# Start-up phase of the graph attention kernel: weight-splitting counters kept per part, first adjacency slabs of two ring slots loaded in stripes, and the Pool and Vector start-up work reordered

A Trainium2 kernel in raw Bass, reviewed for correctness before it was run.

## The reference

~~~python
import numpy as np
import jax
import jax.numpy as jnp
def _softmax(x, axis=-1):
    return jax.nn.softmax(x, axis=axis)
def _gelu(x):
    return jax.nn.gelu(x, approximate=True)
def _silu(x):
    return jax.nn.silu(x)
def _sigmoid(x):
    return jax.nn.sigmoid(x)
def _layernorm(x, axis=-1, eps=1e-05):
    m = jnp.mean(x, axis=axis, keepdims=True)
    v = jnp.var(x, axis=axis, keepdims=True)
    return (x - m) / jnp.sqrt(v + eps)
def _scatter_add(tgt, idx, src, axis=0):
    return tgt.at[idx].add(src)
def _segment_sum(src, seg, n):
    return jax.ops.segment_sum(src, seg, n)
kernel_name = 'mk_adj_resnorm_d1_adj_r2_22cf1c'
def setup_inputs(seed: int=0):
    np.random.seed(seed)
    _w = jnp.asarray
    def _rec_inputs():
        import jax
        import jax.numpy as jnp
        _gk = jax.random.key(seed)
        x = -0.0005207 + 1.001 * jax.random.normal(jax.random.fold_in(_gk, 1), (8192, 128), jnp.float32)
        _w = (1.0 + jnp.arange(8192, dtype=jnp.float32)) ** (-0.5)
        _w = _w / _w.mean()
        _pij = jnp.clip(0.00195312 * _w[:, None] * _w[None, :], 0.0, 1.0)
        _a = jax.random.uniform(jax.random.fold_in(_gk, 2), (8192, 8192)) < _pij
        adj = _a.astype(jnp.int32)
        return (x, adj)
    x, adj = _rec_inputs()
    def _L0_gnn_setup():
        import jax, jax.numpy as jnp
        import numpy as np
        N = 4096
        D_IN = 128
        D_OUT = 128
        NEG_INF = -9000000000000000.0
        key = jax.random.key(seed)
        k1, k2, k3, k4 = jax.random.split(key, 4)
        node_features = jax.random.normal(k1, (N, D_IN), dtype=jnp.float32)
        adjacency_matrix = jax.random.randint(k2, (N, N), 0, 2, dtype=jnp.int32)
        W = jax.random.normal(k3, (D_OUT, D_IN), dtype=jnp.float32) / np.sqrt(D_IN)
        b_W = jnp.zeros((D_OUT,), dtype=jnp.float32)
        a_vec = jax.random.normal(k4, (2 * D_OUT,), dtype=jnp.float32) / np.sqrt(2 * D_OUT)
        b_a = jnp.zeros((1,), dtype=jnp.float32)
        return {'node_features': node_features, 'adjacency_matrix': adjacency_matrix, 'W': W, 'b_W': b_W, 'a_vec': a_vec, 'b_a': b_a}
    _L0_gnn_all = _L0_gnn_setup()
    _L0_gnn_in = {k: v for k, v in _L0_gnn_all.items() if k in ('W', 'b_W', 'a_vec', 'b_a')}
    del _L0_gnn_all
    return {'x': x, 'adj': adj, 'L0_gnn_W': _L0_gnn_in['W'], 'L0_gnn_b_W': _L0_gnn_in['b_W'], 'L0_gnn_a_vec': _L0_gnn_in['a_vec'], 'L0_gnn_b_a': _L0_gnn_in['b_a']}
def reference(x, adj, L0_gnn_W, L0_gnn_b_W, L0_gnn_a_vec, L0_gnn_b_a):
    import jax
    import jax.numpy as jnp
    def _L0_gnn_ref(node_features, adjacency_matrix, W, b_W, a_vec, b_a):
        import jax, jax.numpy as jnp
        import numpy as np
        N = 4096
        D_IN = 128
        D_OUT = 128
        NEG_INF = -9000000000000000.0
        h = node_features @ W.T + b_W
        a1, a2 = (a_vec[:D_OUT], a_vec[D_OUT:])
        e = (h @ a1)[:, None] + (h @ a2)[None, :] + b_a[0]
        e = jnp.where(e > 0, e, 0.2 * e)
        scores = jnp.where(adjacency_matrix > 0, e, jnp.float32(NEG_INF))
        attention = jax.nn.softmax(scores, axis=1)
        h_prime = attention @ h
        return h_prime
    x = _layernorm(x + _L0_gnn_ref(x, adj, L0_gnn_W, L0_gnn_b_W, L0_gnn_a_vec, L0_gnn_b_a), axis=-1)
    return x
_drawn_inputs = setup_inputs
def setup_inputs(seed=0):
    import zlib
    import numpy as np
    out = dict(_drawn_inputs(seed))
    spreads = {'L0_gnn_b_W': (0.0, 0.1)}
    factors = {}
    for name, (base, spread) in spreads.items():
        noise = np.random.default_rng([zlib.crc32(name.encode()), seed]).standard_normal(out[name].shape)
        drawn = base * np.exp(spread * noise) if base else spread * noise
        out[name] = jnp.asarray(drawn.astype(out[name].dtype))
    for name, factor in factors.items():
        out[name] = (out[name] * factor).astype(out[name].dtype)
    return out
~~~

## The kernel before

This version passed the check below.

~~~python
import concourse.bass as bass
from concourse import mybir
from concourse.alu_op_type import AluOpType as ALU
from contextlib import ExitStack
P = 128
F32, F16, U8, U32, I8 = (mybir.dt.float32, mybir.dt.float16, mybir.dt.uint8, mybir.dt.uint32, mybir.dt.int8)
I32, F8 = mybir.dt.int32, mybir.dt.float8e4
ACT = mybir.ActivationFunctionType
AX = mybir.AxisListType
RMAX = bass.bass_isa.ReduceOp.max
D = 128
Q = 4
SLOPE = 0.2
EARLY = 14
X_LOADS = 4
GROUP = 8
HEAD = 2
TAIL = 2
EPS = 1e-5
EDGE = 0x78
POS, NEG = 0x38, 0x40
NEG_SCALE = 0.5
WORD = 0x01010101
W_TOP = 2.0 ** 15
TINY = 1e-30
POOL_STEPS = 5
TAIL_STEPS = 2
def gat_kernel(nc, x, adj, w_in, b_w, a_vec, b_a, out, s_lin):
    N = x.shape[0]
    QC = N // Q
    NB = QC // P
    KT = NB * 4
    BLOCKS = N // P
    PAIRS = BLOCKS // 2
    SLAB = 2
    SLABS = 2
    SC = SLAB * QC
    SW = SC // 4
    RING = 4
    DA = D + 1
    DS = D + 2
    MV = 2 * DA
    ctx = ExitStack()
    with ctx:
        def sb(name, shape, dt):
            return ctx.enter_context(nc.sbuf_tensor(name, shape, dt))
        def sem(name):
            return ctx.enter_context(nc.semaphore(name))
        adj_ring = sb("adj_ring", [P, RING, SC], I32)
        mask_words = sb("mask_words", [P, KT * P], U32)
        turned = sb("turned", [P, 2, SW], U32)
        w_parts = sb("w_parts", [P, KT, 2, MV], F16)
        s2_row = sb("s2_row", [P, QC], F32)
        edge = sb("edge", [P, 2, SC], U8)
        sign = sb("sign", [P, 2, SC], I8)
        scaled = sb("scaled", [P, 2, MV], F32)
        both = sb("both", [P, 2, MV], F32)
        num = sb("num", [P, 2, D], F32)
        x_blk = sb("x_blk", [P, 2, D], F32)
        y_blk = sb("y_blk", [P, 2, D], F32)
        o_blk = sb("o_blk", [P, 2, D], F32)
        h_mean = sb("h_mean", [P, D], F32)
        den = sb("den", [P, 2, 4], F32)
        rest = sb("rest", [P, 2, D], F32)
        minus_half = sb("minus_half", [P, 1], F32)
        stats = sb("stats", [P, 2, 6], F32)
        mv = sb("mv", [P, 2, 4], F32)
        s1_stripe = sb("s1_stripe", [P, N // 32], F32)
        u_row = sb("u_row", [P, 8, BLOCKS], F32)
        a_col = sb("a_col", [P, 2], F32)
        bw_col = sb("bw_col", [P, 1], F32)
        ba_sb = sb("ba_sb", [1, 1], F32)
        ones = sb("ones", [P, P], F32)
        v_col = sb("v_col", [P, 6, KT], F32)
        tops = sb("tops", [P, 20], F32)
        top_all = sb("top_all", [P, 8], F32)
        psum = ctx.enter_context(nc.psum_tensor("psum", [P, 8, 512], F32))
        early = sign[:, :, :].bitcast(F32).rearrange("p u n -> p (u n)")
        sizes = [0, D, DS, DS, DS, 2 * KT, N // P, N // 32, P, P]
        starts = [sum(sizes[:n + 1]) for n in range(len(sizes))]
        w_sb, wt, bias_row, bias_all, s_col, s1_lin, s1_rep, s1_blk, ident = (early[:, a:b] for a, b in zip(starts, starts[1:]))
        bias_row, s1_blk = bias_row[0:1], s1_blk[0:BLOCKS]
        s_col = s_col.rearrange("p (w t) -> p w t", w=2)
        s1_lin = s1_lin.rearrange("p (h i) -> p h i", h=2)
        s1_rep = s1_rep.rearrange("p (h q i) -> p h q i", h=2, q=Q)
        masks = mask_words[:, :].rearrange("p (u m b s i) -> p u m b s i", u=2, m=2, b=NB, s=4)
        masks8 = mask_words[:, :].bitcast(F8).rearrange("p (u m n) -> p u m n", u=2, m=2)
        x_all = adj_ring[:, 2:4, :].bitcast(F32).rearrange("p u n -> p (u n)").rearrange("p (b k d) -> p b k d", b=NB, k=4)
        wide = mask_words[:, KT * P // 2:].bitcast(F32).rearrange("p (m u t d) -> p m u t d", m=2, u=2, d=D)
        hs = x_all.rearrange("p b k d -> p (b k) d")
        xt = adj_ring[:, 1, :].bitcast(F32).rearrange("p (u n) -> p u n", u=SC // 512)
        edge32 = edge[:, :, :].bitcast(U32)
        sign32 = sign[:, :, :].bitcast(U32)
        acc = lambda u, m: psum[:, 2 * u + m, 0:MV]
        ps_xt = lambda g: psum[:, g % 2, :]
        ps_h = lambda g: psum[:, 2 + 2 * (g % 2):4 + 2 * (g % 2), :].rearrange("p a (b n) -> p (a b) n", b=2)
        ps_small = psum[:, 6, :]
        ps_mean = psum[:, 7, 0:D]
        adj_in = [sem(f"adj_in{r}") for r in range(RING)]
        x_in, wts_in, x_blk_in, out_done = [sem(f"x_in{c}") for c in range(X_LOADS)], sem("wts_in"), [sem(f"x_blk_in{u}") for u in range(2)], [sem(f"out_done{u}") for u in range(2)]
        s_out, s2_row_in, s1_lin_in = sem("s_out"), sem("s2_row_in"), sem("s1_lin_in")
        consts, ident0 = sem("consts"), sem("ident0")
        pool_step, den_done, rest_done, rden_done = sem("pool_step"), sem("den_done"), sem("rest_done"), sem("rden_done")
        wt_ps, wt_sb, bias_ps, bias_sb = sem("wt_ps"), sem("wt_sb"), sem("bias_ps"), sem("bias_sb")
        xt_ps, xt_sb, h_ps, h_sb, s_sb = sem("xt_ps"), sem("xt_sb"), sem("h_ps"), sem("h_sb"), sem("s_sb")
        vchain, top_red, aug_hi, aug_lo, mean_ps, mean_sb = sem("vchain"), sem("top_red"), sem("aug_hi"), sem("aug_lo"), sem("mean_ps"), sem("mean_sb")
        v_arg, v_exp, v_scaled, wide_done, w_hi, w_lo = sem("v_arg"), sem("v_exp"), sem("v_scaled"), [sem(f"wide_done{m}") for m in range(3)], [sem(f"w_hi{m}") for m in range(2)], sem("w_lo")
        s1_spread, s1_ps, s1_set, u_arg, u_exp, u_set = sem("s1_spread"), sem("s1_ps"), sem("s1_set"), sem("u_arg"), sem("u_exp"), sem("u_set")
        edge_done, sign_done, code_done, turn_done, mask_done = sem("edge_done"), sem("sign_done"), sem("code_done"), sem("turn_done"), sem("mask_done")
        acc_done, scaled_done, both_done, num_done, y_done, norm_done = (sem(n) for n in ("acc_done", "scaled_done", "both_done", "num_done", "y_done", "norm_done"))
        h_top, tail = sem("h_top"), sem("tail")
        carried = {e: sem(f"carried_{n}") for n, e in (("pool", nc.gpsimd.engine), ("pe", nc.tensor.engine), ("dve", nc.vector.engine))}
        block = ctx.enter_context(nc.Block())
        x_tiles = x.rearrange("(q b c k) d -> q c b (k d)", q=Q, b=NB, c=32)
        adj_rows = adj.rearrange("(r s i) (q n) -> q i r s n", s=SLAB, i=32, q=Q)
        s_tiles = s_lin.rearrange("w (q b c k) -> w q c b k", q=Q, b=NB, c=32)
        def quad(q):
            return slice(32 * q, 32 * q + 32)
        groups = KT // GROUP
        def part(g, m, lo):
            return w_parts[:, g * GROUP:(g + 1) * GROUP, m, lo * DA:lo * DA + D]
        def at_least(eng, semaphore, value, first):
            if not first or value > 0:
                eng.wait_ge(semaphore, value)
        def carry(eng):
            eng.sem_inc(carried[eng.engine], 1)
        @block.sync
        def _(sp):
            def slab_in(pair, i, first):
                slab = pair * 4 + i
                if not first:
                    sp.wait_ge(edge_done, slab - RING + 1)
                for q in range(Q):
                    sp.dma_start(adj_ring[quad(q), i, :].rearrange("p (s n) -> p s n", s=SLAB),
                                 adj_rows[q, :, bass.ds(slab, 1), :, :].rearrange("i r s n -> i (r s) n")).then_inc(adj_in[i], 16)
            for c in range(X_LOADS):
                part = slice(c * NB // X_LOADS, (c + 1) * NB // X_LOADS)
                for q in range(Q):
                    sp.dma_start(x_all[quad(q), part].rearrange("p b k d -> p b (k d)"), x_tiles[q, :, part]).then_inc(x_in[c], 16)
            slab_in(0, 0, True)
            sp.wait_ge(h_sb, NB)
            sp.wait_ge(s_sb, NB)
            for w in range(2):
                for q in range(Q):
                    sp.dma_start(s_tiles[w, q], s_col[quad(q), w, :].rearrange("p (b k) -> p b k", k=4)).then_inc(s_out, 16)
            sp.wait_ge(s_out, 2 * Q * 16)
            for q in range(Q):
                sp.dma_start(s2_row[quad(q), :], s_lin[1:2, q * QC:(q + 1) * QC].to_broadcast([32, QC])).then_inc(s2_row_in, 16)
            sp.dma_start(s1_lin[:], s_lin[0].rearrange("(h s i) -> s h i", h=2, i=32)).then_inc(s1_lin_in, 16)
            sp.dma_start(s1_blk[:], s_lin[0].rearrange("(n p) -> n p", p=P)).then_inc(s1_lin_in, 16)
            slab_in(0, 1, True)
            for i in range(2):
                sp.wait_ge(w_lo, (i + 1) * groups)
                sp.wait_ge(mean_ps, i + 1)
                slab_in(0, 2 + i, True)
            with sp.Fori(1, PAIRS) as pair:
                for i in range(4):
                    slab_in(pair, i, False)
        @block.gpsimd
        def _(pool):
            nc.gpsimd.memset(ident[:], 0.0).then_inc(ident0, 1)
            nc.gpsimd.memset(ones[:], 1.0).then_inc(consts, 1)
            nc.gpsimd.memset(minus_half[:], -0.5).then_inc(consts, 1)
            pool.wait_ge(ident0, 1)
            nc.gpsimd.affine_select(out=ident[:], in_=ident[:], compare_op=ALU.not_equal, fill=1.0, base=0,
                                    pattern=[[-1, P]], channel_multiplier=1).then_inc(consts, 1)
            pool.wait_ge(vchain, 3)
            nc.gpsimd.partition_all_reduce(top_all[:, 0:3], tops[:, 0:3], P, RMAX).then_inc(top_red, 1)
            pool.wait_ge(v_scaled, 2)
            for g in range(groups):
                for m in ((1, 0) if g >= groups - TAIL else (1,)):
                    if g >= 2:
                        pool.wait_ge(w_lo, 2 * (g - 1))
                    for t in range(GROUP):
                        last = nc.gpsimd.tensor_scalar(wide[:, m, g % 2, t, :], hs[:, g * GROUP + t, :],
                                                       v_col[:, 4 + m, g * GROUP + t:g * GROUP + t + 1], 1.0, ALU.mult, ALU.mult)
                    last.then_inc(wide_done[m or 2], 1)
            pool.wait_ge(mean_sb, 1)
            def sums(pair, u):
                blk = pair * 2 + u
                def step(ins, n):
                    ins.then_inc(pool_step, 1)
                    pool.wait_ge(pool_step, blk * POOL_STEPS + n)
                    carry(pool)
                pool.wait_ge(both_done, blk + 1)
                step(nc.gpsimd.tensor_tensor(den[:, u, 0:1], both[:, u, D:DA], both[:, u, MV - 1:MV], ALU.add), 1)
                nc.gpsimd.tensor_scalar(den[:, u, 1:2], den[:, u, 0:1], TINY, top_all[:, 4:5], ALU.max, ALU.mult).then_inc(den_done, 1)
                step(nc.gpsimd.tensor_scalar(den[:, u, 2:3], den[:, u, 0:1], 0.0, None, ALU.is_equal), 2)
                nc.gpsimd.tensor_tensor(num[:, u, :], both[:, u, 0:D], both[:, u, DA:MV - 1], ALU.add).then_inc(num_done, 1)
                step(nc.gpsimd.tensor_scalar(rest[:, u, :], h_mean[:], den[:, u, 2:3], 1.0, ALU.mult, ALU.mult), 3)
                pool.wait_ge(x_blk_in[u], (pair + 1) * 16)
                nc.gpsimd.tensor_tensor(rest[:, u, :], rest[:, u, :], x_blk[:, u, :], ALU.add).then_inc(rest_done, 1)
            def norm(pair, u):
                blk = pair * 2 + u
                def step(ins, n):
                    ins.then_inc(pool_step, 1)
                    pool.wait_ge(pool_step, blk * POOL_STEPS + n)
                    carry(pool)
                pool.wait_ge(y_done, blk + 2)
                carry(pool)
                step(nc.gpsimd.tensor_scalar(mv[:, u, 2:3], mv[:, u, 1:2], EPS, 1.0, ALU.add, ALU.mult), 4)
                step(nc.gpsimd.tensor_tensor(mv[:, u, 3:4], mv[:, u, 2:3], minus_half[:], ALU.pow), 5)
                nc.gpsimd.tensor_scalar(o_blk[:, u, :], y_blk[:, u, :], mv[:, u, 0:1], mv[:, u, 3:4],
                                        ALU.subtract, ALU.mult).then_inc(norm_done, 1)
            def store(pair, u):
                blk = pair * 2 + u
                pool.wait_ge(norm_done, blk + 1)
                pool.dma_start(out[bass.ds(blk * P, P), :], o_blk[:, u, :]).then_inc(out_done[u], 16)
            def both_blocks(pair, first):
                for u in range(2):
                    sums(pair, u)
                    if not first:
                        pool.wait_ge(out_done[u], pair * 16)
                    norm(pair, u)
                    store(pair, u)
            both_blocks(0, True)
            with pool.Fori(1, PAIRS) as pair:
                both_blocks(pair, False)
            for u in range(2):
                pool.wait_ge(out_done[u], PAIRS * 16)
        @block.scalar
        def _(act):
            act.dma_start(w_sb[:], w_in).then_inc(wts_in, 16)
            act.dma_start(a_col[:], a_vec.rearrange("(c o) -> o c", c=2), allow_slow_non_contiguous=True).then_inc(wts_in, 16)
            act.dma_start(bw_col[:], b_w.rearrange("(o c) -> o c", c=1), allow_slow_non_contiguous=True).then_inc(wts_in, 16)
            act.dma_start(bias_row[0:1, 0:D], b_w.rearrange("(c o) -> c o", c=1)).then_inc(wts_in, 16)
            act.dma_start(ba_sb[:], b_a.rearrange("(c o) -> c o", c=1)).then_inc(wts_in, 16)
            for g in range(NB):
                act.wait_ge(xt_ps, g + 1)
                if g >= 2:
                    act.wait_ge(h_ps, g - 1)
                nc.scalar.copy(xt[:, g % 2, :], ps_xt(g)).then_inc(xt_sb, 1)
            act.wait_ge(v_arg, 1)
            nc.scalar.activation(v_col[:, 2, :], v_col[:, 0, :], ACT.Exp).then_inc(v_exp, 1)
            nc.scalar.activation(v_col[:, 3, :], v_col[:, 0, :], ACT.Exp, scale=SLOPE).then_inc(v_exp, 1)
            def high(some):
                for g in some:
                    if g >= 2:
                        act.wait_ge(w_lo, 2 * (g - 1))
                    for t in range(GROUP):
                        last = nc.scalar.mul(wide[:, 0, g % 2, t, :], hs[:, g * GROUP + t, :],
                                             v_col[:, 4, g * GROUP + t:g * GROUP + t + 1])
                    last.then_inc(wide_done[0], 1)
                    act.wait_ge(wide_done[0], g + 1)
                    nc.scalar.copy(part(g, 0, 0), wide[:, 0, g % 2]).then_inc(w_hi[0], 1)
            act.wait_ge(v_scaled, 2)
            high(range(0, HEAD))
            act.wait_ge(s2_row_in, Q * 16)
            act.wait_ge(s1_set, 1)
            def signs(blk, u, sl, first):
                slab = blk * SLABS + sl
                at_least(act, code_done, slab - 1, first)
                for s in range(SLAB):
                    col = slab * SLAB + s
                    nc.scalar.activation(sign[:, sl, s * QC:(s + 1) * QC], s2_row[:], ACT.Sign,
                                         bias=s1_stripe[:, bass.ds(col, 1)]).then_inc(sign_done, 1)
            def rows_of_block():
                act.wait_ge(mean_ps, 2)
                nc.scalar.mul(h_mean[:], ps_mean, 1.0 / N).then_inc(mean_sb, 1)
                act.wait_ge(u_arg, 1)
                nc.scalar.activation(u_row[:, 4:6, :], u_row[:, 2:4, :], ACT.Exp).then_inc(u_exp, 1)
            def scale(blk, u):
                act.wait_ge(acc_done, blk + 1)
                nc.scalar.mul(scaled[:, u, :], acc(u, 0), u_row[:, 4, bass.ds(blk, 1)]).then_inc(scaled_done, 1)
            def load_x(blk, u, first):
                if not first:
                    act.wait_ge(y_done, blk)
                act.dma_start(x_blk[:, u, :], x[bass.ds(blk * P, P), :]).then_inc(x_blk_in[u], 16)
            def iteration(pair):
                for u in range(2):
                    blk = pair * 2 + u
                    signs(blk, u, 0, False)
                    signs(blk, u, 1, False)
                    scale(blk - 2, u)
                    load_x(blk - 1, 1 - u, False)
            for u in range(2):
                signs(u, u, 0, True)
                signs(u, u, 1, True)
                if u == 0:
                    high(range(HEAD, groups - TAIL))
                    rows_of_block()
                else:
                    load_x(0, 0, True)
            with act.Fori(1, PAIRS) as pair:
                iteration(pair)
            load_x(BLOCKS - 1, 1, False)
            for u in range(2):
                scale(BLOCKS - 2 + u, u)
        @block.tensor
        def _(pe):
            pe.wait_ge(consts, 3)
            pe.wait_ge(wts_in, 5 * 16)
            nc.tensor.transpose(ps_small[:, 0:D], w_sb[:], ident[:]).then_inc(wt_ps, 1)
            nc.tensor.matmul(ps_mean[:, 0:2], w_sb[:], a_col[:], start=True, stop=True).then_inc(wt_ps, 1)
            nc.tensor.matmul(ps_mean[0:1, 64:66], bw_col[:], a_col[:], start=True, stop=True).then_inc(wt_ps, 1)
            pe.wait_ge(bias_sb, 1)
            pe.wait_ge(wt_sb, 3)
            nc.tensor.matmul(ps_small[:, 256:256 + DS], ones[0:1, :], bias_row[:], start=True, stop=True).then_inc(bias_ps, 1)
            def turn_x(g):
                if g % (NB // X_LOADS) == 0:
                    pe.wait_ge(x_in[g // (NB // X_LOADS)], Q * 16)
                if g >= 2:
                    pe.wait_ge(xt_sb, g - 1)
                for k in range(4):
                    last = nc.tensor.transpose(ps_xt(g)[:, k * P:(k + 1) * P], x_all[:, g, k, :], ident[:])
                last.then_inc(xt_ps, 1)
            turn_x(0)
            for g in range(NB):
                if g + 1 < NB:
                    turn_x(g + 1)
                pe.wait_ge(xt_sb, g + 1)
                if g >= 2:
                    pe.wait_ge(h_sb, g - 1)
                for k in range(4):
                    last = nc.tensor.matmul(ps_h(g)[:, k, 0:DS], xt[:, g % 2, k * P:(k + 1) * P], wt[:], start=True, stop=True)
                last.then_inc(h_ps, 1)
            pe.wait_ge(h_sb, NB)
            def mean_half(half):
                for t in range(half * KT // 2, (half + 1) * KT // 2):
                    last = nc.tensor.matmul(ps_mean, ones[:], hs[:, t, :], start=(t == 0), stop=(t == KT - 1))
                last.then_inc(mean_ps, 1)
            mean_half(0)
            pe.wait_ge(s1_spread, 1)
            for half in range(2):
                last = nc.tensor.transpose(ps_small[:, half * P:(half + 1) * P],
                                           s1_rep[:, half].rearrange("s q i -> s (q i)"), ident[:])
            nc.tensor.transpose(ps_small[:, 2 * P:2 * P + BLOCKS], s1_blk[:], ident[0:BLOCKS, 0:BLOCKS]).then_inc(s1_ps, 1)
            mean_half(1)
            def block_sums(pair, u, first):
                blk = pair * 2 + u
                if not first:
                    pe.wait_ge(both_done, blk - 1)
                pe.wait_ge(mask_done, 2 * SLABS * (blk + 1))
                if not first:
                    carry(pe)
                for t in range(KT):
                    b, k = divmod(t, 4)
                    if first and u == 0 and t % GROUP == 0:
                        pe.wait_ge(w_lo, 2 * (t // GROUP + 1))
                    for m in range(2):
                        o = b * 4 * P + k
                        last = nc.tensor.matmul(acc(u, m), masks8[:, u, m, o:o + 4 * (P - 1) + 1:4], w_parts[:, t, m, :],
                                                start=(t == 0), stop=(t == KT - 1))
                last.then_inc(acc_done, 1)
            for u in range(2):
                block_sums(0, u, True)
            with pe.Fori(1, PAIRS) as pair:
                for u in range(2):
                    block_sums(pair, u, False)
        @block.vector
        def _(dve):
            def edges(pair, u, sl):
                slot = u * SLABS + sl
                dve.wait_ge(adj_in[slot], (pair + 1) * Q * 16)
                nc.vector.tensor_scalar(edge[:, sl, :], adj_ring[:, slot, :], 0.0, float(EDGE), ALU.is_gt, ALU.mult).then_inc(edge_done, 1)
            dve.wait_ge(wt_ps, 3)
            nc.vector.tensor_copy(wt[:, 0:D], ps_small[:, 0:D]).then_inc(wt_sb, 1)
            nc.vector.tensor_copy(wt[:, D:DS], ps_mean[:, 0:2]).then_inc(wt_sb, 1)
            nc.vector.tensor_scalar(bias_row[0:1, D:D + 1], ps_mean[0:1, 64:65], ba_sb[0:1, 0:1], None, ALU.add).then_inc(bias_sb, 1)
            nc.vector.tensor_copy(bias_row[0:1, D + 1:DS], ps_mean[0:1, 65:66]).then_inc(wt_sb, 1)
            dve.wait_ge(bias_ps, 1)
            nc.vector.tensor_copy(bias_all[:], ps_small[:, 256:256 + DS]).then_inc(bias_sb, 1)
            dve.wait_ge(bias_sb, 2)
            for g in range(NB):
                if g == EARLY:
                    edges(0, 0, 0)
                dve.wait_ge(h_ps, g + 1)
                nc.vector.tensor_tensor(s_col[:, :, 4 * g:4 * g + 4].rearrange("p w t -> p t w"), ps_h(g)[:, :, D:DS],
                                        bias_all[:, D:DS].rearrange("p (a d) -> p a d", a=1).to_broadcast([P, 4, 2]), ALU.add).then_inc(s_sb, 1)
                nc.vector.tensor_tensor(hs[:, 4 * g:4 * g + 4, :], ps_h(g)[:, :, 0:D],
                                        bias_all[:, 0:D].rearrange("p (a d) -> p a d", a=1).to_broadcast([P, 4, D]), ALU.add).then_inc(h_sb, 1)
                if g >= 1:
                    dve.wait_ge(h_sb, g)
                    nc.vector.tensor_reduce(tops[:, 4 + g - 1:4 + g], hs[:, 4 * g - 4:4 * g, :], AX.XY, ALU.max,
                                            apply_absolute_value=True).then_inc(h_top, 1)
            dve.wait_ge(h_sb, NB)
            nc.vector.tensor_reduce(tops[:, 4 + NB - 1:4 + NB], hs[:, KT - 4:KT, :], AX.XY, ALU.max,
                                    apply_absolute_value=True).then_inc(h_top, 1)
            dve.wait_ge(s_sb, NB)
            nc.vector.tensor_reduce(tops[:, 0:1], s_col[:, 1, :], AX.X, ALU.max).then_inc(vchain, 1)
            nc.vector.tensor_reduce(tops[:, 1:2], s_col[:, 1, :], AX.X, ALU.min, negate=True).then_inc(vchain, 1)
            dve.wait_ge(h_top, NB)
            nc.vector.tensor_reduce(tops[:, 2:3], tops[:, 4:4 + NB], AX.X, ALU.max).then_inc(vchain, 1)
            dve.wait_ge(top_red, 1)
            nc.vector.tensor_scalar(v_col[:, 0, :], s_col[:, 1, :], top_all[:, 0:1], None, ALU.subtract).then_inc(v_arg, 1)
            nc.vector.tensor_scalar(top_all[:, 3:4], top_all[:, 2:3], TINY, None, ALU.max).then_inc(vchain, 1)
            dve.wait_ge(vchain, 4)
            nc.vector.reciprocal(top_all[:, 4:5], top_all[:, 3:4]).then_inc(vchain, 1)
            dve.wait_ge(vchain, 5)
            dve.wait_ge(v_exp, 2)
            for m in range(2):
                nc.vector.tensor_scalar(v_col[:, 4 + m, :], v_col[:, 2 + m, :], top_all[:, 4:5], W_TOP, ALU.mult, ALU.mult).then_inc(v_scaled, 1)
            for m in range(2):
                nc.vector.tensor_scalar(w_parts[:, :, m, D], v_col[:, 2 + m, :], W_TOP, None, ALU.mult).then_inc(aug_hi, 1)
            dve.wait_ge(aug_hi, 2)
            for m in range(2):
                nc.vector.scalar_tensor_tensor(w_parts[:, :, m, MV - 1], v_col[:, 2 + m, :], W_TOP, w_parts[:, :, m, D],
                                               ALU.mult, ALU.subtract).then_inc(aug_lo, 1)
            dve.wait_ge(v_scaled, 2)
            def low(some):
                for g in some:
                    for m in (1, 0):
                        if m == 1 or g >= groups - TAIL:
                            if m == 1:
                                dve.wait_ge(wide_done[1], g + 1)
                            else:
                                dve.wait_ge(wide_done[2], g + 1 - (groups - TAIL))
                            nc.vector.tensor_copy(part(g, m, 0), wide[:, m, g % 2]).then_inc(w_hi[m], 1)
                    for m in (1, 0):
                        dve.wait_ge(w_hi[m], g + 1)
                        nc.vector.tensor_tensor(part(g, m, 1), wide[:, m, g % 2], part(g, m, 0), ALU.subtract).then_inc(w_lo, 1)
            def row_factors():
                nc.vector.tensor_scalar(u_row[:, 0, :], ps_small[:, 2 * P:2 * P + BLOCKS], top_all[:, 0:1], None, ALU.add).then_inc(vchain, 1)
                dve.wait_ge(vchain, 6)
                nc.vector.scalar_tensor_tensor(u_row[:, 1, :], u_row[:, 0, :], SLOPE, u_row[:, 0, :], ALU.mult, ALU.max).then_inc(vchain, 1)
                dve.wait_ge(vchain, 7)
                nc.vector.tensor_tensor(u_row[:, 2, :], u_row[:, 0, :], u_row[:, 1, :], ALU.subtract).then_inc(vchain, 1)
                nc.vector.scalar_tensor_tensor(u_row[:, 3, :], u_row[:, 0, :], SLOPE, u_row[:, 1, :], ALU.mult, ALU.subtract).then_inc(vchain, 1)
                dve.wait_ge(vchain, 9)
                nc.vector.engine_nop().then_inc(u_arg, 1)
            def codes(pair, u, sl):
                slab = (pair * 2 + u) * SLABS + sl
                dve.wait_ge(sign_done, SLAB * (slab + 1))
                dve.wait_ge(edge_done, slab + 1)
                nc.vector.scalar_tensor_tensor(edge32[:, sl, :], sign32[:, sl, :], POS * WORD, edge32[:, sl, :],
                                               ALU.bitwise_xor, ALU.bitwise_and).then_inc(code_done, 1)
            def turns(pair, u, sl):
                slab = (pair * 2 + u) * SLABS + sl
                dve.wait_ge(code_done, slab + 1)
                nc.vector.transpose(turned[:, sl, :], edge32[:, sl, :]).then_inc(turn_done, 1)
            def split(pair, u, sl, m):
                slab = (pair * 2 + u) * SLABS + sl
                if m == 0:
                    dve.wait_ge(turn_done, slab + 1)
                src = turned[:, sl, :].rearrange("p (s b i) -> p b s i", s=SLAB, b=NB)
                nc.vector.tensor_scalar(masks[:, u, m, :, sl * SLAB:(sl + 1) * SLAB, :], src, (POS, NEG)[m] * WORD, None,
                                        ALU.bitwise_and).then_inc(mask_done, 1)
            def combine(blk, u):
                dve.wait_ge(scaled_done, blk + 1)
                nc.vector.scalar_tensor_tensor(both[:, u, :], acc(u, 1), u_row[:, 6, bass.ds(blk, 1)], scaled[:, u, :],
                                               ALU.mult, ALU.add).then_inc(both_done, 1)
            def over_den(blk, u):
                dve.wait_ge(den_done, blk + 1)
                nc.vector.reciprocal(den[:, u, 3:4], den[:, u, 1:2]).then_inc(rden_done, 1)
            def add_up(blk, u):
                dve.wait_ge(num_done, blk + 1)
                dve.wait_ge(rest_done, blk + 1)
                dve.wait_ge(rden_done, blk + 1)
                nc.vector.scalar_tensor_tensor(y_blk[:, u, :], num[:, u, :], den[:, u, 3:4], rest[:, u, :], ALU.mult, ALU.add).then_inc(tail, 1)
            def moments(blk, u):
                dve.wait_ge(tail, blk * TAIL_STEPS + 1)
                nc.vector.bn_stats(stats[:, u, :], y_blk[:, u, :]).then_inc(tail, 1)
                dve.wait_ge(tail, blk * TAIL_STEPS + 2)
                carry(dve)
                nc.vector.bn_aggr(mv[:, u, 0:2], stats[:, u, :]).then_inc(y_done, 1)
            def block_codes(pair, u):
                for stage in (edges, codes, turns):
                    for sl in range(SLABS):
                        stage(pair, u, sl)
            low(range(0, HEAD - 1))
            dve.wait_ge(s1_lin_in, 32)
            nc.vector.tensor_copy(s1_rep[:], s1_lin[:].rearrange("p h (a i) -> p h a i", a=1).to_broadcast([P, 2, Q, 32])).then_inc(s1_spread, 1)
            low(range(HEAD - 1, HEAD))
            dve.wait_ge(s1_ps, 1)
            nc.vector.tensor_copy(s1_stripe[:], ps_small[:, 0:2 * P]).then_inc(s1_set, 1)
            row_factors()
            edges(0, 0, 1)
            for stage in (codes, turns):
                for sl in range(SLABS):
                    stage(0, 0, sl)
            for sl in range(SLABS):
                for m in range(2):
                    split(0, 0, sl, m)
            low(range(HEAD, groups))
            dve.wait_ge(u_exp, 1)
            nc.vector.tensor_scalar(u_row[:, 6, :], u_row[:, 5, :], NEG_SCALE, None, ALU.mult).then_inc(u_set, 1)
            nc.vector.engine_nop().then_inc(y_done, 1)
            dve.wait_ge(u_set, 1)
            dve.wait_ge(mean_sb, 1)
            block_codes(0, 1)
            for sl in range(SLABS):
                for m in range(2):
                    split(0, 1, sl, m)
            with dve.Fori(1, PAIRS) as pair:
                for u in range(2):
                    before = pair * 2 + u - 2
                    block_codes(pair, u)
                    combine(before, u)
                    split(pair, u, 0, 0)
                    split(pair, u, 0, 1)
                    split(pair, u, 1, 0)
                    over_den(before, u)
                    split(pair, u, 1, 1)
                    add_up(before, u)
                    moments(before, u)
            for u in range(2):
                before = BLOCKS - 2 + u
                combine(before, u)
                over_den(before, u)
                add_up(before, u)
                moments(before, u)
_INS = ["x", "adj", "L0_gnn_W", "L0_gnn_b_W", "L0_gnn_a_vec", "L0_gnn_b_a"]
def kernel(**inputs):
    import numpy as _np
    import concourse.bacc as _bacc
    from concourse import mybir as _mybir
    from concourse.bass_utils import run_bass_kernel_spmd as _run
    nc = _bacc.Bacc("TRN2", target_bir_lowering=False, num_devices=1)
    arrays, args = {}, []
    for name in _INS:
        a = _np.ascontiguousarray(inputs[name])
        arrays[f"in_{name}"] = a
        args.append(nc.dram_tensor(f"in_{name}", a.shape, _mybir.dt.from_np(a.dtype), kind="ExternalInput").ap())
    n, d = inputs["x"].shape
    out = nc.dram_tensor("out_0", (n, d), _mybir.dt.float32, kind="ExternalOutput").ap()
    s_lin = nc.dram_tensor("s_lin", (2, n), _mybir.dt.float32, kind="Internal").ap()
    gat_kernel(nc, *args, out, s_lin)
    r = _run(nc, [arrays], core_ids=[0])
    return r.results[0]["out_0"]
~~~

## The change

The change shortens the start-up phase, in which the projected features in ring slots 2 and 3 are split into fp16 high and low weights before adjacency data can take their place. One counter per weight part replaces the shared `w_lo`, so the two parts can advance independently. Each half slot is refilled as soon as the feature groups under it are consumed. Pool makes all of its part-1 products before its two part-0 groups, and Vector interleaves the splitting with the edge, code and turn work of the first two blocks.

~~~diff
--- before.py
+++ after.py
@@ -103,9 +103,9 @@
         pool_step, den_done, rest_done, rden_done = sem("pool_step"), sem("den_done"), sem("rest_done"), sem("rden_done")
         wt_ps, wt_sb, bias_ps, bias_sb = sem("wt_ps"), sem("wt_sb"), sem("bias_ps"), sem("bias_sb")
         xt_ps, xt_sb, h_ps, h_sb, s_sb = sem("xt_ps"), sem("xt_sb"), sem("h_ps"), sem("h_sb"), sem("s_sb")
         vchain, top_red, aug_hi, aug_lo, mean_ps, mean_sb = sem("vchain"), sem("top_red"), sem("aug_hi"), sem("aug_lo"), sem("mean_ps"), sem("mean_sb")
-        v_arg, v_exp, v_scaled, wide_done, w_hi, w_lo = sem("v_arg"), sem("v_exp"), sem("v_scaled"), [sem(f"wide_done{m}") for m in range(3)], [sem(f"w_hi{m}") for m in range(2)], sem("w_lo")
+        v_arg, v_exp, v_scaled, wide_done, w_hi, w_lo = sem("v_arg"), sem("v_exp"), sem("v_scaled"), [sem(f"wide_done{m}") for m in range(3)], [sem(f"w_hi{m}") for m in range(2)], [sem(f"w_lo{m}") for m in range(2)]
         s1_spread, s1_ps, s1_set, u_arg, u_exp, u_set = sem("s1_spread"), sem("s1_ps"), sem("s1_set"), sem("u_arg"), sem("u_exp"), sem("u_set")
         edge_done, sign_done, code_done, turn_done, mask_done = sem("edge_done"), sem("sign_done"), sem("code_done"), sem("turn_done"), sem("mask_done")
         acc_done, scaled_done, both_done, num_done, y_done, norm_done = (sem(n) for n in ("acc_done", "scaled_done", "both_done", "num_done", "y_done", "norm_done"))
         h_top, tail = sem("h_top"), sem("tail")
@@ -125,8 +125,11 @@
         def carry(eng):
             eng.sem_inc(carried[eng.engine], 1)
         @block.sync
         def _(sp):
+            def stripe_in(i, s):
+                for q in range(Q):
+                    sp.dma_start(adj_ring[quad(q), i, s * QC:(s + 1) * QC], adj_rows[q, :, i, s, :]).then_inc(adj_in[i], 16)
             def slab_in(pair, i, first):
                 slab = pair * 4 + i
                 if not first:
                     sp.wait_ge(edge_done, slab - RING + 1)
@@ -149,11 +152,13 @@
             sp.dma_start(s1_lin[:], s_lin[0].rearrange("(h s i) -> s h i", h=2, i=32)).then_inc(s1_lin_in, 16)
             sp.dma_start(s1_blk[:], s_lin[0].rearrange("(n p) -> n p", p=P)).then_inc(s1_lin_in, 16)
             slab_in(0, 1, True)
             for i in range(2):
-                sp.wait_ge(w_lo, (i + 1) * groups)
                 sp.wait_ge(mean_ps, i + 1)
-                slab_in(0, 2 + i, True)
+                for s in range(SLAB):
+                    for m in range(2):
+                        sp.wait_ge(w_lo[m], (SLAB * i + s + 1) * groups // (2 * SLAB))
+                    stripe_in(2 + i, s)
             with sp.Fori(1, PAIRS) as pair:
                 for i in range(4):
                     slab_in(pair, i, False)
         @block.gpsimd
@@ -166,12 +171,12 @@
                                     pattern=[[-1, P]], channel_multiplier=1).then_inc(consts, 1)
             pool.wait_ge(vchain, 3)
             nc.gpsimd.partition_all_reduce(top_all[:, 0:3], tops[:, 0:3], P, RMAX).then_inc(top_red, 1)
             pool.wait_ge(v_scaled, 2)
-            for g in range(groups):
-                for m in ((1, 0) if g >= groups - TAIL else (1,)):
+            for m, some in ((1, range(groups)), (0, range(groups - TAIL, groups))):
+                for g in some:
                     if g >= 2:
-                        pool.wait_ge(w_lo, 2 * (g - 1))
+                        pool.wait_ge(w_lo[m], g - 1)
                     for t in range(GROUP):
                         last = nc.gpsimd.tensor_scalar(wide[:, m, g % 2, t, :], hs[:, g * GROUP + t, :],
                                                        v_col[:, 4 + m, g * GROUP + t:g * GROUP + t + 1], 1.0, ALU.mult, ALU.mult)
                     last.then_inc(wide_done[m or 2], 1)
@@ -235,9 +240,9 @@
             nc.scalar.activation(v_col[:, 3, :], v_col[:, 0, :], ACT.Exp, scale=SLOPE).then_inc(v_exp, 1)
             def high(some):
                 for g in some:
                     if g >= 2:
-                        act.wait_ge(w_lo, 2 * (g - 1))
+                        act.wait_ge(w_lo[0], g - 1)
                     for t in range(GROUP):
                         last = nc.scalar.mul(wide[:, 0, g % 2, t, :], hs[:, g * GROUP + t, :],
                                              v_col[:, 4, g * GROUP + t:g * GROUP + t + 1])
                     last.then_inc(wide_done[0], 1)
@@ -335,9 +340,10 @@
                     carry(pe)
                 for t in range(KT):
                     b, k = divmod(t, 4)
                     if first and u == 0 and t % GROUP == 0:
-                        pe.wait_ge(w_lo, 2 * (t // GROUP + 1))
+                        for m in range(2):
+                            pe.wait_ge(w_lo[m], t // GROUP + 1)
                     for m in range(2):
                         o = b * 4 * P + k
                         last = nc.tensor.matmul(acc(u, m), masks8[:, u, m, o:o + 4 * (P - 1) + 1:4], w_parts[:, t, m, :],
                                                 start=(t == 0), stop=(t == KT - 1))
@@ -350,9 +356,9 @@
         @block.vector
         def _(dve):
             def edges(pair, u, sl):
                 slot = u * SLABS + sl
-                dve.wait_ge(adj_in[slot], (pair + 1) * Q * 16)
+                dve.wait_ge(adj_in[slot], pair * Q * 16 + (Q if slot < 2 else SLAB * Q) * 16)
                 nc.vector.tensor_scalar(edge[:, sl, :], adj_ring[:, slot, :], 0.0, float(EDGE), ALU.is_gt, ALU.mult).then_inc(edge_done, 1)
             dve.wait_ge(wt_ps, 3)
             nc.vector.tensor_copy(wt[:, 0:D], ps_small[:, 0:D]).then_inc(wt_sb, 1)
             nc.vector.tensor_copy(wt[:, D:DS], ps_mean[:, 0:2]).then_inc(wt_sb, 1)
@@ -396,20 +402,17 @@
             for m in range(2):
                 nc.vector.scalar_tensor_tensor(w_parts[:, :, m, MV - 1], v_col[:, 2 + m, :], W_TOP, w_parts[:, :, m, D],
                                                ALU.mult, ALU.subtract).then_inc(aug_lo, 1)
             dve.wait_ge(v_scaled, 2)
-            def low(some):
-                for g in some:
-                    for m in (1, 0):
-                        if m == 1 or g >= groups - TAIL:
-                            if m == 1:
-                                dve.wait_ge(wide_done[1], g + 1)
-                            else:
-                                dve.wait_ge(wide_done[2], g + 1 - (groups - TAIL))
-                            nc.vector.tensor_copy(part(g, m, 0), wide[:, m, g % 2]).then_inc(w_hi[m], 1)
-                    for m in (1, 0):
-                        dve.wait_ge(w_hi[m], g + 1)
-                        nc.vector.tensor_tensor(part(g, m, 1), wide[:, m, g % 2], part(g, m, 0), ALU.subtract).then_inc(w_lo, 1)
+            def low(g, m):
+                if m == 1 or g >= groups - TAIL:
+                    if m == 1:
+                        dve.wait_ge(wide_done[1], g + 1)
+                    else:
+                        dve.wait_ge(wide_done[2], g + 1 - (groups - TAIL))
+                    nc.vector.tensor_copy(part(g, m, 0), wide[:, m, g % 2]).then_inc(w_hi[m], 1)
+                dve.wait_ge(w_hi[m], g + 1)
+                nc.vector.tensor_tensor(part(g, m, 1), wide[:, m, g % 2], part(g, m, 0), ALU.subtract).then_inc(w_lo[m], 1)
             def row_factors():
                 nc.vector.tensor_scalar(u_row[:, 0, :], ps_small[:, 2 * P:2 * P + BLOCKS], top_all[:, 0:1], None, ALU.add).then_inc(vchain, 1)
                 dve.wait_ge(vchain, 6)
                 nc.vector.scalar_tensor_tensor(u_row[:, 1, :], u_row[:, 0, :], SLOPE, u_row[:, 0, :], ALU.mult, ALU.max).then_inc(vchain, 1)
@@ -456,29 +459,41 @@
             def block_codes(pair, u):
                 for stage in (edges, codes, turns):
                     for sl in range(SLABS):
                         stage(pair, u, sl)
-            low(range(0, HEAD - 1))
+            low(0, 1)
+            low(0, 0)
             dve.wait_ge(s1_lin_in, 32)
             nc.vector.tensor_copy(s1_rep[:], s1_lin[:].rearrange("p h (a i) -> p h a i", a=1).to_broadcast([P, 2, Q, 32])).then_inc(s1_spread, 1)
-            low(range(HEAD - 1, HEAD))
+            low(1, 1)
+            low(1, 0)
             dve.wait_ge(s1_ps, 1)
             nc.vector.tensor_copy(s1_stripe[:], ps_small[:, 0:2 * P]).then_inc(s1_set, 1)
             row_factors()
+            low(2, 1)
             edges(0, 0, 1)
-            for stage in (codes, turns):
-                for sl in range(SLABS):
-                    stage(0, 0, sl)
+            codes(0, 0, 0)
+            low(3, 1)
+            codes(0, 0, 1)
+            for sl in range(SLABS):
+                turns(0, 0, sl)
             for sl in range(SLABS):
                 for m in range(2):
                     split(0, 0, sl, m)
-            low(range(HEAD, groups))
+            for g, m in ((2, 0), (3, 0), (4, 1), (5, 1), (4, 0), (5, 0)):
+                low(g, m)
+            edges(0, 1, 0)
+            for g, m in ((6, 1), (7, 1), (6, 0), (7, 0)):
+                low(g, m)
             dve.wait_ge(u_exp, 1)
             nc.vector.tensor_scalar(u_row[:, 6, :], u_row[:, 5, :], NEG_SCALE, None, ALU.mult).then_inc(u_set, 1)
             nc.vector.engine_nop().then_inc(y_done, 1)
             dve.wait_ge(u_set, 1)
             dve.wait_ge(mean_sb, 1)
-            block_codes(0, 1)
+            edges(0, 1, 1)
+            for stage in (codes, turns):
+                for sl in range(SLABS):
+                    stage(0, 1, sl)
             for sl in range(SLABS):
                 for m in range(2):
                     split(0, 1, sl, m)
             with dve.Fori(1, PAIRS) as pair:
~~~

## The check

The check is the build for the chip, then a run in the instruction-level simulator with its race detector on. The run must end, and the outputs must be finite and agree with the reference within bounds. The ways it can end:

A. it passes
B. a data race: two accesses to the same memory (SBUF, PSUM or DRAM) that nothing orders, a PSUM bank conflict among them
C. a semaphore race: a wait that different increments can meet, or an increment or clear that is not ordered with a wait and can change what the wait sees
D. deadlock or hang: instructions wait on each other for ever, whether the build finds the cycle, the simulator stops, or the run times out
E. NaN or inf turns up in an output or on the way
F. wrong values: finite, but they differ from the reference by more than the check allows
G. a read of memory that was never written or still holds another tile's data, or an access out of bounds
H. the build refuses the kernel: no space, an operand or instruction that the hardware rules do not allow, or a check of the builder such as low-precision accumulation
I. the chip stops the program with an error

## The review, before the run

Sizes: QC=2048, KT=64, groups=8, SLAB=2, SC=4096, PAIRS=32. `hs` lies over ring slots 2 and 3. Each 2048-word stripe holds 16 tiles, which is two groups.

**Stripe overwrite of `hs` (highest risk).** The gate is `(SLAB * i + s + 1) * groups // (2 * SLAB)`, giving 2, 4, 6, 8. Slot 2 stripe 0 covers groups 0–1, stripe 1 covers 2–3, and slot 3 covers 4–5 and 6–7. `w_lo[m] >= n` means `low(0..n-1, m)` has finished.
- Each `low` waits on Pool's `wide_done` or on ACT's `w_hi[0]`. ACT's copy itself waits on `wide_done[0]`, so every scaling read of `hs` is behind the gate.
- The PE mean reads tiles 0–31 before `mean_ps` 1 and tiles 32–63 before 2, and SP waits `i + 1`.
- The `tops` reductions precede `low` on Vector.

**Stripe addressing.** `adj_rows[q, :, i, s, :]` is [32, 2048] with r = 2 or 3, the same slab as `pair*4+i` at pair 0. The destination columns `s*QC:(s+1)*QC` match the "(s n)" layout of `slab_in`.

**`adj_in` counts (least trusted place).** Slots 2 and 3 receive 8 DMAs, or 128, in pair 0 and 64 in each later pair. Vector waits `pair*64 + 128`. Slots 0 and 1 receive 64 each time, and the wait is `pair*64 + 64`. Every wait asks for the full sum issued so far. The next refill is held by `edge_done >= slab - RING + 1`, so no later increment can stand in for a missing one. The `edges` order is still slots 0, 1, 2, 3.

**`wide` reuse.** Each part has two slots.
- Pool part 1 at group g waits `w_lo[1] >= g-1`, so `low(g-2, 1)` is done.
- ACT part 0 waits `w_lo[0] >= g-1`.
- Pool part 0 at groups 6 and 7 waits 5 and 6, so it follows ACT's groups 4 and 5 and Vector's reads of them.

**`w_hi[0]` has two incrementers.** ACT adds six and Vector adds two. Vector waits for 6 in `low(5,0)` before its first own increment in `low(6,0)`, so the counts cannot mix. `w_lo[0]` and `w_lo[1]` are each incremented by Vector alone, in group order.

**Deadlock trace.**
- `low(2,1)` and `low(3,1)` need Pool groups 2 and 3, which need `w_lo[1]` at 1 and 2; both are already reached.
- `codes(0,0,*)` need signs, which need `s1_set`, set earlier.
- `low(2,0)` to `low(5,0)` follow ACT's second `high`, whose waits are 1 to 4 and are met in turn.
- `edges(0,1,0)` needs both slot 2 stripes, gated at 4 in each part. `low(3,1)` and `low(3,0)` come before it, and SP has no later wait in front of those stripes.
- `low(6,0)` and `low(7,0)` need Pool after its part-1 run; that run needs `w_lo[1] >= 6`, met by `low(5,1)`.
- `edges(0,1,1)` follows all sixteen `low` calls, so the gate of 8 is met.

**Early `edges(0,1,0)`.** It overwrites `edge[:, 0]`. Its last reader is `turns(0,0,0)`, and `split(0,0,0,0)` has already waited on that `turn_done`.

**Masks over `wide`.** `wide` is the u=1 half of `mask_words`. `split(0,0)` writes only the u=0 half, and `split(0,1)` still follows every `low`.

**PE weights.** At each group PE waits both `w_lo[m] >= t // GROUP + 1`. The extra columns D and MV-1 are written earlier on Vector.

**PSUM.** No new access; the bank users and their gates are unchanged.

**Build.** All five engines' uses of `w_lo` now index the list. One semaphore is added, about 69 in all against the 256 on the core, of which some are reserved. The loop wait uses the same register arithmetic as neighbouring waits.

**Numerics.** Each weight comes from the same operations on the same engine; only the order moved. Nothing reads memory that was not written.

Chances: A 87%, B 4%, C 2%, D 3%, E 0.5%, F 1%, G 0.5%, H 1.5%, I 0.5%.

Forecast: A.

## The result

The version passed the check.

## Why

The passing run shows only that this code is accepted. The orderings below come from reading it, and every slip named is not run.

**Ring slots under `hs`.** A stripe is 2048 words, or 16 tiles, or two groups. SP waits `sp.wait_ge(w_lo[m], (SLAB * i + s + 1) * groups // (2 * SLAB))` for both parts, giving 2, 4, 6, 8. Each `low` waits for the product it splits, so those counts cover every scaling read of the stripe by Pool and ACT. The mean on PE is covered by `sp.wait_ge(mean_ps, i + 1)`, since 32 tiles fill one slot. Gating on part 1 alone would have let a DMA write groups that ACT had still to scale.

**Why the counter had to be split.** `low(2, 1)` and `low(3, 1)` now run before `low(2, 0)`. One shared counter would read 6 at that point. The old ACT wait `2 * (g - 1)` for group 4 is 6, so ACT could overwrite `wide[:, 0, 0]` before `low(2, 0)` read it. The old PE wait `2 * (t // GROUP + 1)` for group 2 is also 6, so PE could read part-0 low columns not yet written. `act.wait_ge(w_lo[0], g - 1)` and PE's wait on both counters remove this.

**`adj_in` sums.** Slots 2 and 3 receive 8 × 16 = 128 in pair 0, then 64 per pair. Vector waits `pair * Q * 16 + (Q if slot < 2 else SLAB * Q) * 16`, the whole sum issued so far. The old wait would have asked for 64 of 128 in pair 0. In later pairs it would already have been met by the earlier trips' increments. The next refill is held by `sp.wait_ge(edge_done, slab - RING + 1)`.

**Order on Vector.** `edges(0, 1, 0)` waits for both stripes of slot 2, and SP issues the second only at 4 in each part. `low(3, 1)` and `low(3, 0)` precede it in Vector's code. Placed before `low(3, 0)`, Vector would have waited for a DMA that waits for Vector. `edges(0, 1, 1)` likewise follows all sixteen calls.

**Order on Pool.** The part-1 run comes first and needs at most `w_lo[1]` = 6, which `low(5, 1)` supplies. The two part-0 groups need `w_lo[0]` at 5 and 6, from `low(4, 0)` and `low(5, 0)`. With the part-0 run first, Pool would wait for 5 while Vector stood at `low(0, 1)` waiting for `wide_done[1]`, and neither could move.

**`w_hi[0]`.** ACT adds six and Vector two. `low(5, 0)` waits for 6 before `low(6, 0)` adds its first, so the sources cannot be confused.

**Reused buffers.** `edges(0, 1, 0)` rewrites `edge[:, 0]` after `split(0, 0, 0, 0)` has waited for `turn_done` 1. `wide` lies under the u=1 masks, which are written after the last `low`.

The evidence does not settle how much time was saved, how close the values came to the bounds, or which waits could be weakened safely.

## On a chip

No chip run is shown, so neither the speed-up nor the behaviour under real DMA and engine timing is settled. The Trainium skill's DMA page says that DMAs sharing a semaphore can fill each other's count at intermediate values; by the code, every `adj_in` wait asks for the full sum issued so far, which avoids that case.

## The review in hindsight

The forecast was right. The deciding step was to turn each changed wait into numbers and set it beside the order of `low` calls: gates of 2, 4, 6, 8 against groups per stripe, and 128 then 64 per pair on `adj_in`. Tracing `edges(0, 1, 0)` against `low(3, 0)`, and Pool's part-1 run against `low(5, 1)`, answered the deadlock suspicion; the part-0 waits of 5 and 6 were numbered under `wide` reuse.

One step is thin. "The `tops` reductions precede `low` on Vector" rests on program order alone. One line that closes it is `dve.wait_ge(h_top, NB)`: it makes Vector wait until all those reads of `hs` have completed, well before any `w_lo` increment releases a stripe. The review also did not work out why the shared counter would fail under the new order, which is the reason the split was needed; the conclusion does not depend on it.

## What to carry to other kernels

When a change reorders work that one counter used to track, list the value of that counter after each step of the new order, and check that the finished work each wait names still includes all that the waiter needs; if not, recompute the wait or give each stream its own counter. When a load is cut into more DMAs on only some trips, recompute the expected sum for every later trip as well as the first, wait for the full sum issued so far, and check that the next load on that semaphore is held until that wait has passed. When a consumer is moved earlier, walk its producer's gate back to the same engine and confirm that the increments it needs come earlier in the code.
